# A change to a kernel

A Trainium2 kernel in Tile. Each change is traced through the code before it is run; then its result is given, and at the end why.

## The inputs

From the reference program:

~~~python
kernel_name = 'mk_adj_resnorm_d2_adj_512_b29884'
def setup_inputs(seed: int = 0):
    np.random.seed(seed)
    _w = jnp.asarray
    def _rec_inputs():
        import jax
        import jax.numpy as jnp
        _gk = jax.random.key(seed)
        x = -0.0005207 + 1.001 * jax.random.normal(jax.random.fold_in(_gk, 1), (4096, 512), jnp.float32)
        _a = jax.random.bernoulli(jax.random.fold_in(_gk, 2), 0.0078125, (4096, 4096))
        _af = _a.astype(jnp.float32)
        adj = _af
        return x, adj
    x, adj = _rec_inputs()
    def _L0_gnn_setup():
        import jax, jax.numpy as jnp
        import numpy as np
        N = 4096
        IN = 512
        D = 128
        H = 4
        SLOPE = 0.2
        NEG = -1e+30
        key = jax.random.key(seed)
        ks = jax.random.split(key, 8)
        stdv = 1.0 / np.sqrt(H * D)
        inputs = jax.random.normal(ks[0], (N, IN), jnp.float32)
        adjacency = jax.random.randint(ks[1], (N, N), 0, 2).astype(jnp.float32)
        weight = jax.random.uniform(ks[2], (IN, H * D), jnp.float32, -stdv, stdv)
        weight_u = jax.random.uniform(ks[3], (H, D, 1), jnp.float32, -1.0, 1.0)
        weight_v = jax.random.uniform(ks[4], (H, D, 1), jnp.float32, -1.0, 1.0)
        bias = jax.random.uniform(ks[5], (1, H * D), jnp.float32, -stdv, stdv)
        proj_w = jax.random.normal(ks[6], (IN, H * D), jnp.float32) * 0.02
        proj_b = jnp.zeros((H * D,), jnp.float32)
        return {'inputs': inputs, 'adjacency': adjacency, 'weight': weight, 'weight_u': weight_u, 'weight_v': weight_v, 'bias': bias, 'proj_w': proj_w, 'proj_b': proj_b}
    _L0_gnn_all = _L0_gnn_setup()
    _L0_gnn_in = {k: v for k, v in _L0_gnn_all.items() if k in ('weight', 'weight_u', 'weight_v', 'bias', 'proj_w', 'proj_b', )}
    del _L0_gnn_all
    def _L1_gnn_setup():
        import jax, jax.numpy as jnp
        import numpy as np
        N = 4096
        INPUT_DIM = 512
        KEY_DIM = 64
        OUT_DIM = 512
        N_HEADS = 8
        IDENTITY_BIAS = 0.01
        MASK_VAL = 1e+16
        def _xavier(key, shape, gain=np.sqrt(2.0)):
            std = gain * np.sqrt(2.0 / (shape[-2] + shape[-1]))
            return jax.random.normal(key, shape, dtype=jnp.float32) * np.float32(std)
        key = jax.random.key(seed)
        kx, ka, kk, kq, kv, ko = jax.random.split(key, 6)
        node_matrix = jax.random.normal(kx, (N, INPUT_DIM), dtype=jnp.float32)
        adjacency_matrix = jax.random.bernoulli(ka, 0.01, (N, N)).astype(jnp.float32)
        Wks = _xavier(kk, (N_HEADS, INPUT_DIM, KEY_DIM))
        Wqs = _xavier(kq, (N_HEADS, INPUT_DIM, KEY_DIM))
        Wvs = _xavier(kv, (N_HEADS, INPUT_DIM, KEY_DIM))
        Wo = _xavier(ko, (N_HEADS, KEY_DIM, OUT_DIM))
        return {'node_matrix': node_matrix, 'adjacency_matrix': adjacency_matrix, 'Wks': Wks, 'Wqs': Wqs, 'Wvs': Wvs, 'Wo': Wo}
    _L1_gnn_all = _L1_gnn_setup()
    _L1_gnn_in = {k: v for k, v in _L1_gnn_all.items() if k in ('Wks', 'Wqs', 'Wvs', 'Wo', )}
    del _L1_gnn_all
    return {
        "x": x,
        "adj": adj,
        "L0_gnn_weight": _L0_gnn_in["weight"],
        "L0_gnn_weight_u": _L0_gnn_in["weight_u"],
        "L0_gnn_weight_v": _L0_gnn_in["weight_v"],
        "L0_gnn_bias": _L0_gnn_in["bias"],
        "L0_gnn_proj_w": _L0_gnn_in["proj_w"],
        "L0_gnn_proj_b": _L0_gnn_in["proj_b"],
        "L1_gnn_Wks": _L1_gnn_in["Wks"],
        "L1_gnn_Wqs": _L1_gnn_in["Wqs"],
        "L1_gnn_Wvs": _L1_gnn_in["Wvs"],
        "L1_gnn_Wo": _L1_gnn_in["Wo"],
    }
~~~

## The kernel

This version passes the check below. Parts that the changes do not touch are left out, as marked.

~~~python
from contextlib import ExitStack
import concourse.bass as bass
import concourse.tile as tile
from concourse import mybir
from concourse.masks import make_identity
from concourse._compat import with_exitstack
F32 = mybir.dt.float32
BF16 = mybir.dt.bfloat16
I32 = mybir.dt.int32
F8 = mybir.dt.float8e4
AF = mybir.ActivationFunctionType
ALU = mybir.AluOpType
AX = mybir.AxisListType
DRAM = bass.MemoryType.DRAM
PSUM = bass.MemoryType.PSUM
P = 128
EPS = 1e-5
NEG = -1e30
SLOPE = 0.2
MASK_VAL = 1e16
IDENTITY_BIAS = 0.01
LOWEST = -3.0e38
F_MAX = 40.0
SUM_MIN = 1e-20
SUM_MAX = 1e30
class Later:
    def __init__(self):
        self.n = 0
        self.todo = []
    def at(self, steps, fn):
        self.todo.append((self.n + steps, fn))
    def step(self):
        self.n += 1
        due = [fn for n, fn in self.todo if n <= self.n]
        self.todo = [(n, fn) for n, fn in self.todo if n > self.n]
        for fn in due:
            fn()
    def flush(self):
        while self.todo:
            self.step()
# ... lines 41 to 57 left out
):
    nc = tc.nc
    N, D = x.shape
    H0, D0, _ = weight_u.shape
    H1, _, KD = wks.shape
    NT = N // P
    NG = NT // 4
    KC = D // P
    PW = 1024
    NP = N // PW
    BT = PW // P
    LA = 6
    HP = P // KD
    const = ctx.enter_context(tc.tile_pool(name="gconst", bufs=1))
    small = ctx.enter_context(tc.tile_pool(name="gsmall", bufs=3))
    dram = ctx.enter_context(tc.tile_pool(name="gdram", bufs=1, space=DRAM))
    ident = const.tile([P, P], F32, name="ident")
    make_identity(nc, ident)
    minus_half = const.tile([P, 1], F32, name="minus_half")
    nc.gpsimd.memset(minus_half, -0.5)
    base_d = [dram.tile([P, D], F32, name=f"base_d{i}") for i in range(NT)]
    x1_d = [dram.tile([P, D], F32, name=f"x1_d{i}") for i in range(NT)]
    q_d = [dram.tile([P, KC, 4, P], F32, name=f"q_d{g}") for g in range(NG)]
    def rows(src, g):
        return src[g * 4 * P:(g + 1) * 4 * P, :].rearrange("(t p) d -> p t d", p=P)
    def on_all_partitions(src, n):
        return bass.AP(tensor=src.tensor, offset=src.offset, ap=[[0, P], [1, n]])
    def layernorm(dst, y):
        st = small.tile([P, 6], F32, name="bn_st")
        nc.vector.bn_stats(st, y)
        mv = small.tile([P, 2], F32, name="bn_mv")
        nc.vector.bn_aggr(mv, st)
        ve = small.tile([P, 1], F32, name="bn_ve")
        nc.gpsimd.tensor_scalar(ve, mv[:, 1:2], EPS, None, op0=ALU.add)
        rs = small.tile([P, 1], F32, name="bn_rs")
        nc.gpsimd.tensor_tensor(rs, ve, minus_half, op=ALU.pow)
        nc.vector.tensor_scalar(dst, y, mv[:, 0:1], rs, op0=ALU.subtract, op1=ALU.mult)
    def transpose_group(dst, src, psum, tag):
        for c in range(KC):
            p = psum.tile([P, 4, P], F32, name=tag)
            for t in range(4):
                nc.tensor.transpose(p[:, t, :], src[:, t, c * P:(c + 1) * P], ident)
            if c % 2:
                nc.vector.tensor_copy(dst[:, c, :], p.rearrange("p t r -> p (t r)"))
            else:
                nc.scalar.activation(dst[:, c, :], p.rearrange("p t r -> p (t r)"), AF.Copy)
    def attention(heads, width, values, front, finish, ring, work, psum, copy_engine):
        pending = []
        state = {}
        def drain():
            if pending:
                pending.pop(0)()
        def products(i, h, c, k, pt):
            def go():
                o = state[i]["o"]
                for b in range(4):
                    j = c * BT + k * 4 + b
                    nc.tensor.matmul(o[:, h * width:(h + 1) * width], pt[:, b, :],
                                     values[:, j, h * width:(h + 1) * width],
                                     start=(j == 0), stop=(j == NT - 1))
                if h == heads - 1 and j == NT - 1:
                    s = state.pop(i)
                    finish(i, s["o"], s["nm"], s["sums"])
            return go
        def back(i, h, c):
            s = state[i]
            if h == 0 and c == 0:
                s["o"] = psum.tile([P, heads * width], F32, name="o_ps", bufs=1)
            z = s.pop((h, c))
            nc.scalar.activation(z, z, AF.Exp, bias=s["nm"][:, h:h + 1], scale=1.0,
                                 accum_out=s["sums"][:, h, c:c + 1])
            for k in range(BT // 4):
                p = psum.tile([P, 4, P], F32, name="t_ps", bufs=2)
# ... lines 131 to 133 left out
                pt = work.tile([P, 4, P], F32, name="pt", bufs=3)
# ... lines 135 to 141 left out
        for n in range(len(steps) + LA):
            if n < len(steps):
                i, h, c = steps[n]
                if h == 0 and c == 0:
                    state[i] = {
                        "nm": small.tile([P, heads], F32, name="nm"),
                        "sums": small.tile([P, heads, NP], F32, name="sums"),
                    }
                if c == 0:
                    mx = small.tile([P, NP], F32, name="mx")
                z = ring.tile([P, PW], F32, name="z")
# ... lines 153 to 161 left out
    def one_over_sums(sums, heads):
        total = small.tile([P, heads], F32, name="total")
        nc.vector.tensor_reduce(total, sums, AX.X, ALU.add)
        rinv = small.tile([P, heads], F32, name="rinv")
        nc.vector.reciprocal(rinv, total)
        return rinv
    with tc.tile_pool(name="l0", bufs=1) as l0:
        support = l0.tile([P, NT, D], F32, name="support")
        f1_b = l0.tile([P, H0, N], F32, name="f1_b")
        f2 = l0.tile([P, NT, H0], F32, name="f2")
        with tc.tile_pool(name="l0s", bufs=2) as sp, \
                tc.tile_pool(name="l0sp", bufs=2, space=PSUM) as ps:
            w_sb = sp.tile([P, KC, D], F32, name="w_sb", bufs=1)
            pw_sb = sp.tile([P, KC, D], F32, name="pw_sb", bufs=1)
            uv = sp.tile([P, 2, D], F32, name="uv", bufs=1)
            bb = sp.tile([P, 2, D], F32, name="bb", bufs=1)
            xs = {}
            def load_x(g):
                xs[g] = sp.tile([P, 4, D], F32, name="x_sb")
                nc.sync.dma_start(xs[g], rows(x, g))
# ... lines 182 to 189 left out
            for g in range(NG):
                if g + 1 < NG:
                    load_x(g + 1)
                xg = xs.pop(g)
                xT = sp.tile([P, KC, 4 * P], F32, name="xT")
                transpose_group(xT, xg, ps, "t_ps")
                f1 = sp.tile([P, 4, H0], F32, name="f1")
                for t in range(4):
                    i = 4 * g + t
                    s_ps = ps.tile([P, D], F32, name="s_ps")
# ... lines 200 to 202 left out
                    b_ps = ps.tile([P, D], F32, name="b_ps")
# ... lines 204 to 207 left out
                    for k, f in ((0, f1[:, t, :]), (1, f2[:, i, :])):
                        prod = sp.tile([P, H0, D0], F32, name="prod")
# ... lines 210 to 212 left out
                    base = sp.tile([P, D], F32, name="base")
# ... lines 214 to 216 left out
                for h in range(H0):
                    p = ps.tile([P, 4, P], F32, name="f_ps")
# ... lines 219 to 223 left out
        with tc.tile_pool(name="l0w", bufs=2) as wp, \
                tc.tile_pool(name="l0r", bufs=LA + 2) as ring, \
                tc.tile_pool(name="l0p", bufs=1, space=PSUM) as ps:
            adjs = {}
            bases = {}
            def load_adj(i, c):
                adjs[i, c] = wp.tile([P, PW], F32, name="adj_sb", bufs=NP + 1)
                nc.sync.dma_start(adjs[i, c], adj[i * P:(i + 1) * P, c * PW:(c + 1) * PW])
            def front0(i, h, c, z, m):
                if i == 0 and h == 0:
                    load_adj(0, c)
                if h == 1 and c == 0:
                    bases[i] = wp.tile([P, D], F32, name="y0")
# ... lines 237 to 242 left out
                pen = wp.tile([P, PW], F32, name="pen")
# ... lines 244 to 249 left out
            def finish0(i, o, nm, sums):
                rinv = one_over_sums(sums, H0)
                nc.vector.scalar_tensor_tensor(rinv, nm, -NEG, rinv, op0=ALU.not_equal,
                                               op1=ALU.mult)
                agg = wp.tile([P, H0, D0], F32, name="agg", bufs=1)
                nc.vector.tensor_mul(agg, o.rearrange("p (h d) -> p h d", h=H0),
                                     rinv[:, :, None].to_broadcast([P, H0, D0]))
                y = bases.pop(i)
                nc.vector.tensor_add(y, y, agg.rearrange("p h d -> p (h d)"))
                layernorm(y, y)
                nc.sync.dma_start(x1_d[i], y)
            attention(H0, D0, support, front0, finish0, ring, wp, ps, lambda k: "scalar")
    with tc.tile_pool(name="l1", bufs=1) as l1:
        kT = l1.tile([P, KC, N], F32, name="kT")
        v = l1.tile([P, NT, D], F32, name="v")
        wo_sb = l1.tile([P, KC, D], F32, name="wo_sb")
        nc.scalar.dma_start(wo_sb, wo.rearrange("(c a) k e -> (a k) c e", a=HP))
        with tc.tile_pool(name="l1s", bufs=2) as sp, \
                tc.tile_pool(name="l1sp", bufs=2, space=PSUM) as ps:
            w3 = {}
            for name, src in (("wk", wks), ("wv", wvs), ("wq", wqs)):
                w3[name] = sp.tile([P, KC, H1, KD], F32, name=name, bufs=1)
# ... lines 272 to 276 left out
            def load_x1(g):
                x1s[g] = sp.tile([P, 4, D], F32, name="x1_sb")
                for t in range(4):
                    nc.sync.dma_start(x1s[g][:, t, :], x1_d[4 * g + t])
            load_x1(0)
            for g in range(NG):
                if g + 1 < NG:
                    load_x1(g + 1)
                xT = sp.tile([P, KC, 4 * P], F32, name="x1T", bufs=1)
                transpose_group(xT, x1s.pop(g), ps, "t_ps")
                qg = sp.tile([P, KC, 4 * P], F32, name="q_sb", bufs=1)
                for m in range(KC):
                    k_ps = ps.tile([P, 4 * P], F32, name="k_ps")
# ... lines 290 to 293 left out
                    q_ps = ps.tile([P, 4 * P], F32, name="q_ps")
# ... lines 295 to 299 left out
                for t in range(4):
                    v_ps = ps.tile([P, D], F32, name="v_ps")
# ... lines 302 to 305 left out
        with tc.tile_pool(name="l1w", bufs=2) as wp, \
                tc.tile_pool(name="l1r", bufs=LA + 2) as ring, \
                tc.tile_pool(name="l1p", bufs=1, space=PSUM) as ps:
# ... lines 309 to 311 left out
            def load_q(i):
                qs[i] = wp.tile([P, KC, P], F32, name="qT")
                nc.sync.dma_start(qs[i], q_d[i // 4][:, :, i % 4, :])
            def load_pen(i, c):
                a = wp.tile([P, PW], F32, name="pen_sb", bufs=NP + 1)
                nc.sync.dma_start(a, adj[i * P:(i + 1) * P, c * PW:(c + 1) * PW])
                d = i * P - c * PW
                diag = 0 <= d < PW
                if diag:
                    nc.vector.tensor_tensor(a[:, d:d + P], a[:, d:d + P], ident, op=ALU.max)
                nc.gpsimd.tensor_scalar(a, a, -1.0, MASK_VAL, op0=ALU.add, op1=ALU.mult)
                if diag:
                    nc.vector.scalar_tensor_tensor(a[:, d:d + P], ident, IDENTITY_BIAS,
                                                   a[:, d:d + P], op0=ALU.mult, op1=ALU.add)
                pens[i, c] = a
            def front1(i, h, c, z, m):
                if i == 0 and h == 0:
                    if c == 0:
                        load_q(0)
                    load_pen(0, c)
                if h == 1 and c == 0:
                    x1t[i] = wp.tile([P, D], F32, name="y1")
# ... lines 334 to 337 left out
                s_ps = ps.tile([P, PW], F32, name="s_ps", bufs=2)
# ... lines 339 to 348 left out
            def finish1(i, o, nm, sums):
                rinv = one_over_sums(sums, H1)
                o_sb = wp.tile([P, H1, KD], F32, name="o_sb", bufs=1)
# ... lines 352 to 354 left out
                t_ps = ps.tile([P, KC, P], F32, name="m_ps")
                for c in range(KC):
                    nc.tensor.transpose(t_ps[:, c, :], flat[:, c * P:(c + 1) * P], ident)
                oT = wp.tile([P, KC, P], F32, name="oT", bufs=1)
                nc.vector.tensor_copy(oT, t_ps)
                y_ps = ps.tile([P, D], F32, name="m_ps")
                for c in range(KC):
                    nc.tensor.matmul(y_ps, oT[:, c, :], wo_sb[:, c, :],
                                     start=(c == 0), stop=(c == KC - 1))
                y = x1t.pop(i)
                nc.vector.tensor_add(y, y, y_ps)
                layernorm(y, y)
                nc.sync.dma_start(out[i * P:(i + 1) * P, :], y)
# ... lines 368 to 386 left out
):
    nc = tc.nc
    N, D = x.shape
    H0, D0, _ = weight_u.shape
    H1, _, KD = wks.shape
    NT = N // P
    G = 512
    NG = N // G
    GT = G // P
    KC = D // P
    HP = P // KD
    NP1 = H1 // HP
    CH = 8
    NCH = NT // CH
    W0 = D0 + 1
    W = 1024
    NW = N // W
    WT = W // P
    CJ = 4
    NCJ = NT // CJ
    BK = 3
    MS = 64
    MA = 32
    ctx.enter_context(tc.manual_schedule())
    main = ctx.enter_context(ExitStack())
    const = main.enter_context(tc.tile_pool(name="const", bufs=1))
    small = main.enter_context(tc.tile_pool(name="small", bufs=6))
    dram = main.enter_context(tc.tile_pool(name="dram", bufs=1, space=DRAM))
    ident = const.tile([P, P], F32, name="ident")
    make_identity(nc, ident)
    minus_half = const.tile([P, 1], F32, name="minus_half")
    nc.gpsimd.memset(minus_half, -0.5)
    ones = const.tile([P, KD], F32, name="ones")
    nc.gpsimd.memset(ones, 1.0)
    ident_e = const.tile([P, P], F32, name="ident_e")
    nc.vector.tensor_scalar(ident_e, ident, 1.0100501670841679, None, op0=ALU.mult)
    most = const.tile([P, NG * NP1], F32, name="most")
    total = const.tile([P, NG * NP1], F32, name="total")
    base_d = [dram.tile([P, D], F32, name=f"base_d{i}") for i in range(NT)]
    x1_d = [dram.tile([P, D], F32, name=f"x1_d{i}") for i in range(NT)]
    sup_d = [dram.tile([P, NT, W0], F32, name=f"sup_d{h}") for h in range(H0)]
    fr_d = [dram.tile([2, H0, W], F32, name=f"fr_d{w}") for w in range(NW)]
    adj_d = [[dram.tile([W, CJ * P], BF16, name=f"adj_d{w}_{c}") for c in range(NCJ)]
             for w in range(NW)]
    adjT_d = [[dram.tile([P, CJ, W], F8, name=f"adjT_d{w}_{c}") for c in range(NCJ)]
              for w in range(NW)]
    x1T_d = [dram.tile([P, KC, G], F32, name=f"x1T_d{g}") for g in range(NG)]
    k_d = [[dram.tile([P, 2, G], F32, name=f"k_d{m}_{c}") for c in range(NCH)]
           for m in range(NP1)]
    v_d = [[dram.tile([P, CH, P], F32, name=f"v_d{m}_{c}") for c in range(NCH)]
           for m in range(NP1)]
    q_d = [[dram.tile([P, G], F32, name=f"q_d{m}_{g}") for g in range(NG)]
           for m in range(NP1)]
    def on_all_partitions(src, n):
        return bass.AP(tensor=src.tensor, offset=src.offset, ap=[[0, P], [1, n]])
    def normal_factors(y):
        st = small.tile([P, 6], F32, name="bn_st")
        nc.vector.bn_stats(st, y)
        mv = small.tile([P, 2], F32, name="bn_mv")
        nc.vector.bn_aggr(mv, st)
        ve = small.tile([P, 1], F32, name="bn_ve")
        nc.gpsimd.tensor_scalar(ve, mv[:, 1:2], EPS, None, op0=ALU.add)
        rs = small.tile([P, 1], F32, name="bn_rs")
        nc.gpsimd.tensor_tensor(rs, ve, minus_half, op=ALU.pow)
        nb = small.tile([P, 1], F32, name="bn_nb")
# ... lines 452 to 454 left out
    def count_ok(count):
        ok = small.tile([P, 8], F32, name="ok")
        ends = small.tile([P, 6], F32, name="ends")
        for n, op in ((0, ALU.max), (2, ALU.min)):
            nc.vector.tensor_reduce(ends[:, 2 + n:4 + n],
                                    span[:, :, n:n + 2].rearrange("p g k -> p k g"), AX.X, op)
        nc.vector.tensor_reduce(ends[:, 0:1], total, AX.X, ALU.add)
        nc.vector.tensor_reduce(ends[:, 1:2], most, AX.X, ALU.add)
        for n, (value, limit, op) in enumerate((
                (ends[:, 2:3], F_MAX, ALU.is_le), (ends[:, 3:4], F_MAX, ALU.is_le),
                (ends[:, 4:5], -F_MAX, ALU.is_ge), (ends[:, 5:6], -F_MAX, ALU.is_ge),
                (ends[:, 0:1], SUM_MAX, ALU.is_le), (ends[:, 1:2], 1.0 / SUM_MIN, ALU.is_le))):
            nc.vector.tensor_scalar(ok[:, n:n + 1], value, limit, None, op0=op)
        all_ok = small.tile([P, 1], F32, name="all_ok")
        nc.vector.tensor_reduce(all_ok, ok[:, 0:6], AX.X, ALU.min)
        nc.tensor.matmul(count, all_ok, ones[:, 0:1], start=True, stop=True)
        nc.vector.tensor_copy(counted, count)
    def wait_by_tile(name, bufs, **kw):
        return tc.tile_pool(name=name, bufs=bufs, reuse_waits="tile", **kw)
    span = const.tile([P, NG, 4], F32, name="span")
    counted = const.tile([1, 1], I32, name="counted")
    right = main.enter_context(ExitStack())
    xp = right.enter_context(tc.tile_pool(name="xp", bufs=2, space=PSUM, side="right"))
    later = Later()
    with tc.tile_pool(name="l0", bufs=NG) as l0, \
            tc.tile_pool(name="l0t", bufs=NCJ) as adjT_p, \
            tc.tile_pool(name="l0w", bufs=2) as wp, \
            tc.tile_pool(name="op", bufs=6, space=PSUM) as op:
        LA = 3
# ... lines 484 to 488 left out
        def narrow(w, c):
            if w:
                token = small.tile([P, 1], F32, name="token")
                nc.vector.memset(token, 0.0)
                seen = small.tile([P, 1], F32, name="seen")
                nc.gpsimd.tensor_copy(seen, token)
            nc.gpsimd.dma_start(adj_d[w][c],
                                adj[w * W:(w + 1) * W, c * CJ * P:(c + 1) * CJ * P])
        def turn_in0(w, c):
            stage[w, c] = adjT_p.tile([P, CJ, W], BF16, name="stage", bufs=2)
            nc.sync.dma_start_transpose(stage[w, c], adj_d[w][c])
        def shrink(w, c, k):
            if k == 0:
                adjT[w, c] = pools[w % 2][0].tile([P, CJ, W], F8, name="adjT", bufs=NCJ)
            nc.scalar.activation(adjT[w, c][:, k, :], stage[w, c][:, k, :], AF.Copy,
                                 saturate=False)
        def keep(w, c):
            nc.sync.dma_start(adjT_d[w][c], adjT[w, c])
        def values(n, g):
            sup[n, g] = pools[n % 2][1].tile([P, GT, W0], F32, name="sup_t", bufs=NG)
            return sup[n, g]
        def load_fr(w, h):
            fr_t[w, h] = wp.tile([P, 2, W], F32, name="fr_t")
            src = fr_d[w]
            nc.sync.dma_start(
                fr_t[w, h],
                bass.AP(tensor=src.tensor, offset=src.offset + h * W,
                        ap=[[0, P], [H0 * W, 2], [1, W]]))
        def front(w, h, j):
            fr = fr_t[w, h]
            if j % 2 == 0:
                z = wp.tile([P, 2, W], F8, name="z")
# ... lines 521 to 524 left out
                az = wp.tile([P, 2, W], F8, name="az")
# ... lines 526 to 529 left out
            p = wp.tile([P, W], F32, name="p", bufs=LA + 1)
# ... lines 531 to 534 left out
        with tc.tile_pool(name="l0s", bufs=2) as sp:
            w_sb = [sp.tile([P, D], F32, name=f"w_sb{c}", bufs=1) for c in range(KC)]
            pw_sb = [sp.tile([P, D], F32, name=f"pw_sb{c}", bufs=1) for c in range(KC)]
            uv = sp.tile([P, 2, D], F32, name="uv", bufs=1)
            bb = sp.tile([P, 2, D], F32, name="bb", bufs=1)
            xs = {}
            def load_x(g):
                for t in range(GT):
                    i = g * GT + t
                    xs[i] = sp.tile([P, D], F32, name="x_sb", bufs=3 * GT)
                    nc.sync.dma_start(xs[i], x[i * P:(i + 1) * P, :])
# ... lines 546 to 555 left out
            def factors(g, s4):
                t0, t1 = g * GT, (g + 1) * GT
                a = sp.tile([P, GT, H0], F32, name="aj")
                nc.scalar.activation(a, fs[g][:, 0], AF.Exp)
                dj[g] = l0.tile([P, GT, H0], F32, name="dj")
                nc.scalar.activation(dj[g], fs[g][:, 0], AF.Exp, scale=SLOPE - 1.0)
                fr = sp.tile([P, 2, H0, GT], F32, name="fr")
# ... lines 563 to 577 left out
                def rest():
                    p = op.tile([P, G], F32, name="o_ps")[0:2 * H0 * GT, 0:P]
                    nc.tensor.transpose(p, fr.rearrange("p k h t -> p (k h t)"), ident)
                    row = sp.tile([2 * H0 * GT, P], F32, name="fr_row")
                    nc.vector.tensor_copy(row, p)
                    r0 = g * G % W
                    nc.sync.dma_start(
                        fr_d[g * G // W][:, :, r0:r0 + G].rearrange(
                            "k h (t r) -> (k h) t r", r=P), row)
# ... lines 587 to 597 left out
            def turn_x(g, c):
                if c == 0:
                    xTs[g] = sp.tile([P, KC, G], F32, name="xT")
                p = xp.tile([P, GT, P], F32, name="x_ps")
                for t in range(GT):
                    nc.tensor.transpose(p[:, t, :], xs[g * GT + t][:, c * P:(c + 1) * P], ident)
                dst = xTs[g][:, c, :]
                if c % 2:
                    nc.vector.tensor_copy(dst, p.rearrange("p t r -> p (t r)"))
                else:
                    nc.scalar.activation(dst, p.rearrange("p t r -> p (t r)"), AF.Copy)
            for c in range(KC):
                turn_x(0, c)
            for g in range(NG):
                xg = [xs[g * GT + t] for t in range(GT)]
                xT = xTs.pop(g)
                if g == 0:
                    nc.gpsimd.tensor_add(bb[:, 0, :], bb[:, 0, :], bb[:, 1, :])
                for t in range(GT):
                    nc.gpsimd.tensor_tensor(xg[t], xg[t], bb[:, 0, :], op=ALU.add)
                fs[g] = l0.tile([P, 2, GT, H0], F32, name="f")
                s4 = sp.tile([P, GT, H0, W0], F32, name="s4")
                for t in range(GT):
                    i = g * GT + t
                    if t == 1 and g + 2 < NG:
                        load_x(g + 2)
                    for fn in beside.get(i, []):
                        fn()
                    s_ps = op.tile([P, G], F32, name="o_ps")
                    for c in range(KC):
                        nc.tensor.matmul(s_ps, xT[:, c, t * P:(t + 1) * P], w_sb[c],
                                         start=(c == 0), stop=(c == KC - 1))
                    if g + 1 < NG and t == GT - 1:
                        turn_x(g + 1, t)
                    b_ps = op.tile([P, G], F32, name="o_ps")
                    for c in range(KC):
                        nc.tensor.matmul(b_ps, xT[:, c, t * P:(t + 1) * P], pw_sb[c],
                                         start=(c == 0), stop=(c == KC - 1))
                    if g + 1 < NG and t < GT - 1:
                        turn_x(g + 1, t)
                    nc.scalar.activation(s4[:, t, :, 0:D0],
                                         s_ps.rearrange("p (h d) -> p h d", h=H0), AF.Copy)
                    for k in range(2):
                        prod = sp.tile([P, H0, D0], F32, name="prod")
# ... lines 642 to 645 left out
                    base = sp.tile([P, D], F32, name="base", bufs=4)
# ... lines 647 to 652 left out
        wk = turn_p.tile([P, KC, H1, KD], F32, name="wk", bufs=1)
        xTs = {}
        def load_w(dst, src, c):
            nc.sync.dma_start(dst[:, c], src[:, c * P:(c + 1) * P, :].rearrange("h p k -> p h k"))
        def load_xT(g):
            xTs[g] = turn_p.tile([P, KC, G], F32, name="xT1")
            nc.sync.dma_start(xTs[g], x1T_d[g])
        with wait_by_tile("l0v", 2) as vp:
            pools[1] = vp, vp
            def beside_unit(w, h, j):
                n = w * H0 + h
                if j == 2 * LA and n + 1 < len(passes):
                    w1, h1 = passes[n + 1]
                    load_fr(w1, h1)
# ... lines 667 to 669 left out
                if w + 1 < NW:
                    for c in range(NCJ):
# ... lines 672 to 677 left out
                        for k in range(CJ):
                            if u == 58 + 9 * c + 4 * k // 3:
                                shrink(w + 1, c, k)
                elif u % 4 == 0 and NT <= u < NT + 4 * KC:
                    load_w(wk, wks, (u - NT) // 4)
                elif h == H0 - 1 and j in (NT // 2, NT // 2 + CJ):
                    load_xT((j - NT // 2) // CJ)
            def finish(w, h, o):
                if h == 0:
                    agg_t[w] = turn_p.tile([P, WT, H0, D0], F32, name="agg", bufs=1)
                rinv = {}
                def invert(k):
                    width = min(BK, WT - k * BK)
                    den = small.tile([P, BK], F32, name="den")
                    nc.vector.tensor_scalar(den[:, 0:width], o[k][:, 0:width, D0], 1e-30, None,
                                            op0=ALU.max)
                    rinv[k] = small.tile([P, BK], F32, name="rinv")
                    nc.vector.reciprocal(rinv[k][:, 0:width], den[:, 0:width])
                def divide(t):
                    k, b = t // BK, t % BK
                    nc.scalar.activation(agg_t[w][:, t, h, :], o[k][:, b, 0:D0], AF.Copy,
                                         scale=rinv[k][:, b:b + 1])
# ... lines 700 to 706 left out
            def add_base(w, t):
                nc.gpsimd.dma_start(agg_t[w][:, t].rearrange("p h d -> p (h d)"),
                                    base_d[w * WT + t], accum_op=ALU.add)
            def close(w, t):
                i = w * WT + t
                y = agg_t[w][:, t].rearrange("p h d -> p (h d)")
                rs, nb = normal_factors(y)
                def normalise():
                    nc.scalar.activation(y, y, AF.Identity, bias=nb, scale=rs)
                    nc.sync.dma_start(x1_d[i], y)
                later.at(6, normalise)
                later.at(8 if w + 1 < NW else 11, lambda: turn(y, i))
            def turn(y, i):
                p = xp.tile([P, KC, P], F32, name="x_ps")
                for c in range(KC):
                    nc.tensor.transpose(p[:, c, :], y[:, c * P:(c + 1) * P], ident)
                later.at(2, lambda: turned(p, i))
            def turned(p, i):
                x1T = turn_p.tile([P, KC, P], F32, name="x1T", bufs=4)
                nc.scalar.activation(x1T, p, AF.Copy)
                nc.sync.dma_start(x1T_d[i // GT][:, :, i % GT * P:(i % GT + 1) * P], x1T)
            for n, (w, h, j) in enumerate(steps):
                if n + LA < len(steps):
                    beside_unit(*steps[n + LA])
                    front(*steps[n + LA])
                if j == 0:
                    o_t[w, h] = [op.tile([P, G], F32, name="o_ps")[:, 0:BK * W0].rearrange(
                        "p (b d) -> p b d", b=BK) for _ in range((WT + BK - 1) // BK)]
                o = o_t[w, h]
                p = p_t.pop((w, h, j))
                s = sup[w * H0 + h, j // GT][:, j % GT, :]
                for t in range(WT):
                    nc.tensor.matmul(o[t // BK][:, t % BK, :], p[:, t * P:(t + 1) * P], s,
                                     start=(j == 0 and t % BK == 0), stop=(j == NT - 1),
                                     skip_group_check=True)
                if j == NT - 1:
                    finish(w, h, o_t.pop((w, h)))
                later.step()
            for _ in range(4 + WT):
                later.step()
    with wait_by_tile("l1", 1) as l1, wait_by_tile("l1a", 2) as lp, \
            wait_by_tile("l1p", 3, space=PSUM) as ps:
        wo_sb = l1.tile([P, KC, D], F32, name="wo_sb")
        nc.scalar.dma_start(wo_sb, wo.rearrange("(c a) k e -> (a k) c e", a=HP))
        kt, vt, qt, at, mdt, pt, pw, q_sum, o_t, o_sb, on_t = ({} for _ in range(11))
        def load_adjT(w, c):
            at[w, c] = lp.tile([P, CJ, W], F8, name="adjT1", bufs=NCJ + 3)
            nc.sync.dma_start(at[w, c], adjT_d[w][c])
        def mask(g, j):
            r = g * G % W
            return at[g * G // W, j // CJ][:, j % CJ, r:r + G]
        def finish_md(g, t):
            if t == 0:
                mdt[g] = lp.tile([P, GT, G], F32, name="md", bufs=1)
            nc.scalar.activation(mdt[g][:, t, :], mask(g, g * GT + t), AF.Copy)
            d = mdt[g][:, t, t * P:(t + 1) * P]
            nc.vector.tensor_tensor(d, d, ident_e, op=ALU.max)
        def load_kv(g, m, c):
            kt[g, m, c] = lp.tile([P, 2 * G], F32, name="k_sb", bufs=3)
            nc.sync.dma_start(kt[g, m, c], k_d[m][c].rearrange("p a r -> p (a r)"))
            vt[g, m, c] = lp.tile([P, CH, P], F32, name="v_sb", bufs=3)
            nc.sync.dma_start(vt[g, m, c], v_d[m][c])
        def load_q(g, m):
            qt[g, m] = lp.tile([P, G], F32, name="q_sb")
            nc.sync.dma_start(qt[g, m], q_d[m][g])
        def score(g, m, j):
            s = ps.tile([P, HP, G], F32, name="s_ps")
            a = j % CH * P
            k = kt[g, m, j // CH]
            for c in range(0, P, MS):
                for e in range(HP):
                    r = slice(e * KD, (e + 1) * KD)
                    nc.tensor.matmul(s[c:c + MS, e, :], k[r, a + c:a + c + MS],
                                     qt[g, m][r, :], start=True, stop=True)
            return s
        first = {}
        with wait_by_tile("l1s", 2) as sp:
            wq = sp.tile([P, KC, H1, KD], F32, name="wq", bufs=1)
            wv = sp.tile([P, KC, H1, KD], F32, name="wv", bufs=1)
            for dst, src in ((wq, wqs), (wv, wvs)):
                for c in range(KC):
                    load_w(dst, src, c)
            wk, wq, wv = (w.rearrange("p c h k -> p c (h k)") for w in (wk, wq, wv))
            def keys_or_queries(g, w, dst):
                for m in range(0, NP1, 2):
                    s = ps.tile([P, HP, G], F32, name="s_ps")
                    for n in range(2):
                        for c in range(KC):
                            nc.tensor.matmul(s[:, n, :], w[:, c, (m + n) * P:(m + n + 1) * P],
                                             xTs[g][:, c, :], start=(c == 0), stop=(c == KC - 1))
                    kq = sp.tile([P, HP, G], F32, name="kq")
                    if w is wk:
                        nc.vector.tensor_copy(kq, s)
                    else:
                        nc.scalar.activation(kq, s, AF.Copy, scale=float(KD) ** -0.5)
                    for n in range(2):
                        nc.sync.dma_start(dst[m + n][g // 2][:, g % 2, :] if w is wk
                                          else dst[m + n][g], kq[:, n, :])
                    later.step()
                    later.step()
            def all_values(g):
                vg = sp.tile([P, GT, D], F32, name="vg")
                for t in range(0, GT, 2):
                    at_end = g == NG - 1 and t == GT - 2
                    if at_end:
                        for n in range(3):
                            first[n] = score(0, 0, n)
                            nc.scalar.activation(first[n], first[n], AF.Exp)
                        v2 = [xp.tile([P, GT, P], F32, name="x_ps").rearrange("p t r -> p (t r)")
                              for _ in range(2)]
                    else:
                        v2 = ps.tile([P, HP, G], F32, name="s_ps")
                        v2 = [v2[:, n, :] for n in range(2)]
                    for n in range(2):
                        for c in range(KC):
                            nc.tensor.matmul(v2[n], xTs[g][:, c, (t + n) * P:(t + n + 1) * P],
                                             wv[:, c, :], start=(c == 0), stop=(c == KC - 1))
                    nc.scalar.activation(vg[:, t, :], v2[0], AF.Copy)
                    if at_end:
                        nc.scalar.activation(vg[:, t + 1, :], v2[1], AF.Copy)
                    else:
                        nc.vector.tensor_copy(vg[:, t + 1, :], v2[1])
                    later.step()
                    later.step()
                for m in range(NP1):
                    nc.sync.dma_start(v_d[m][g // 2][:, g % 2 * GT:(g % 2 + 1) * GT, :],
                                      vg[:, :, m * P:(m + 1) * P])
            keys_or_queries(0, wk, k_d)
            keys_or_queries(1, wk, k_d)
            for g in range(NG):
                if g and g + 1 < NG:
                    load_xT(g + 1)
                if g == NG - 3:
                    load_adjT(0, 0)
                    load_adjT(0, 1)
                    load_q(0, 0)
                    load_kv(0, 0, 0)
                if g == NG - 2:
                    for c in range(2, NCJ):
                        load_adjT(0, c)
                if g == NG - 1:
                    for t in range(GT):
                        finish_md(0, t)
                if g > 1:
                    keys_or_queries(g, wk, k_d)
                keys_or_queries(g, wq, q_d)
                all_values(g)
                xTs.pop(g)
            later.flush()
        right.close()
        with wait_by_tile("l1w", 2) as wp, wait_by_tile("l1o", 1, space=PSUM) as op:
            NB = 3
            later = Later()
            pairs = [(g, m) for g in range(NG) for m in range(NP1)]
            units = [(g, m, j) for g, m in pairs for j in range(NT)]
            index = {u: n for n, u in enumerate(units)}
            def loads(u):
                n = index[u]
                g, m, j = u
                if j % CH == 0:
                    if n + CH < len(units):
                        g1, m1, j1 = units[n + CH]
                        if j1 == 0:
                            load_q(g1, m1)
                        load_kv(g1, m1, j1 // CH)
                if m == NP1 - 1 and (g + 1) * G % W == 0 and g + 1 < NG and j % CJ == 0:
                    for c in ((0, 1) if j == 0 else (j // CJ + 1,) if j // CJ + 1 < NCJ else ()):
                        load_adjT((g + 1) * G // W, c)
                if m == 0 and g and j // GT == g - 1:
                    finish_md(g, j % GT)
            def scores(g, m, j):
                loads((g, m, j))
                return first[index[g, m, j]] if index[g, m, j] in first else score(g, m, j)
            def weigh(g, m, j, s):
                if index[g, m, j] not in first:
                    nc.scalar.activation(s, s, AF.Exp)
                p = wp.tile([P, HP, G], F32, name="p1", bufs=18)
                keep = mdt[g][:, j % GT, :] if j // GT == g else mask(g, j)
                nc.vector.tensor_tensor(p, s, keep[:, None, :].to_broadcast([P, HP, G]),
                                        op=ALU.mult)
                pt[g, m, j] = pw[g, m, j] = p
            def kind(g, m, i):
                if i == 0:
                    return None
                if i % 4 == 3 or (g, m) == pairs[-1] and i >= NT // 2 - 4:
                    return nc.vector
                return nc.gpsimd
            def add_up(g, m, j):
                if j % 2 == 0:
                    return
                a, b = pt.pop((g, m, j - 1)), pt.pop((g, m, j))
                who = kind(g, m, j // 2)
                def first():
                    q_sum[g, m] = wp.tile([P, HP, G], F32, name="q_sum")
                    nc.gpsimd.tensor_tensor(q_sum[g, m], a, b, op=ALU.add)
                def join():
                    if who is nc.vector:
                        nc.vector.tensor_tensor(a, a, b, op=ALU.add)
                    else:
                        nc.gpsimd.dma_start(a, b, accum_op=ALU.add)
                def add():
                    q = q_sum[g, m]
                    nc.gpsimd.tensor_tensor(q, q, a, op=ALU.add)
                if who is None:
                    later.at(1, first)
                    return
                later.at(2, join)
                if (g, m, j) == units[-1]:
                    last_sum.append(a)
                else:
                    later.at(3 if who is nc.vector else 5, add)
            last_sum = []
            def products(g, m, j):
                if j == 0:
                    o_t[g, m] = op.tile([P, 2, G], F32, name="o1_ps")
                o = o_t[g, m]
                p = pw.pop((g, m, j))
                v = vt[g, m, j // CH]
                for n in range(2):
                    r = slice(n * MS, (n + 1) * MS)
                    for e in range(HP):
                        c = slice(e * KD, (e + 1) * KD)
                        nc.tensor.matmul(o[c, n, :], v[r, j % CH, c], p[r, e, :],
                                         start=(j == 0), stop=(j == NT - 1))
            def all_sums(qs, s):
                for n, q in enumerate(qs):
                    for c in range(0, P, MA):
                        nc.tensor.matmul(s[c:c + MA, :], ones[:, 0:MA], q[:, c // KD, :],
                                         start=(n == 0), stop=(n == len(qs) - 1))
            def divide(g, m, s):
                if m == 0:
                    on_t[g] = wp.tile([P, NP1, G], F32, name="on")
                n = index[g, m, 0] // NT
                den = wp.tile([P, G], F32, name="den1", bufs=1)
                nc.scalar.activation(den, s, AF.Copy, accum_out=total[:, n:n + 1])
                r = wp.tile([P, G], F32, name="r1", bufs=1)
                def invert(t):
                    a = slice(t * P, (t + 1) * P)
                    nc.vector.reciprocal(r[:, a], den[:, a])
                def rest():
                    nc.scalar.activation(den, r, AF.Copy, accum_out=most[:, n:n + 1])
                    nc.gpsimd.tensor_tensor(on_t[g][:, m, :], o_sb.pop((g, m)), r, op=ALU.mult)
                for t in range(GT):
                    later.at(1 + t, lambda t=t: invert(t))
                later.at(GT + 2, rest)
            def divide_at_once(g, m, s):
                n = index[g, m, 0] // NT
                r = wp.tile([P, G], F32, name="r1", bufs=1)
                o = o_sb.pop((g, m))
                for t in range(GT):
                    a = slice(t * P, (t + 1) * P)
                    nc.vector.reciprocal(r[:, a], s[:, a])
                    nc.vector.tensor_tensor(on_t[g][:, m, a], o[:, a], r[:, a], op=ALU.mult)
                for src, sums in ((s, total), (r, most)):
                    den = wp.tile([P, G], F32, name="den1", bufs=1)
                    nc.scalar.activation(den, src, AF.Copy, accum_out=sums[:, n:n + 1])
            def project(g, t, s, ms=range(NP1)):
                for m in ms:
                    nc.tensor.matmul(s, on_t[g][:, m, t * P:(t + 1) * P], wo_sb[:, m, :],
                                     start=(m == 0), stop=(m == NP1 - 1))
            def load_y(g, t):
                y_t[g, t] = wp.tile([P, D], F32, name="y1", bufs=5)
                nc.sync.dma_start(y_t[g, t], x1_d[g * GT + t])
            def close1(g, t, s, wait=4):
                i = g * GT + t
                y = y_t.pop((g, t))
                nc.vector.tensor_tensor(y, y, s, op=ALU.add)
                rs, nb = normal_factors(y)
                def normalise():
                    nc.scalar.activation(y, y, AF.Identity, bias=nb, scale=rs)
                    nc.sync.dma_start(out[i * P:(i + 1) * P, :], y)
                later.at(wait, normalise)
            per_pair = [list(range(j, min(j + NB, NT))) for j in range(0, NT, NB)]
            n_short = 6
            ends = [NB * n - (n > n_short) for n in range(len(per_pair) + 1)]
            last_pair = [list(range(a, b)) for a, b in zip(ends, ends[1:])]
            tiles = [(g, t) for g in range(NG) for t in range(GT)]
            last, y_t = [], {}
            def step(batch, extra_sum, extra_tile, wait=4):
                got = [scores(*u) for u in batch]
                if extra_tile and extra_tile not in y_t:
                    load_y(*extra_tile)
                if extra_sum or extra_tile:
                    extra = ps.tile([P, HP, G], F32, name="s_ps")
                if extra_sum:
                    all_sums([q_sum.pop(extra_sum)], extra[:, 0, :])
                if extra_tile:
                    project(*extra_tile, extra[:, 1, :])
                for u, su in zip(batch, got):
                    weigh(*u, su)
                if extra_tile:
                    close1(*extra_tile, extra[:, 1, :], wait)
                if extra_sum:
                    divide(*extra_sum, extra[:, 0, :])
                for u in batch:
                    add_up(*u)
                for g, m, j in last:
                    products(g, m, j)
                for g, m, j in last:
                    if j == NT - 1:
                        o_sb[g, m] = wp.tile([P, G], F32, name="o_sb")
                        o = o_t.pop((g, m))
                        nc.scalar.activation(o_sb[g, m], o[:, 0, :], AF.Copy)
                        nc.vector.tensor_tensor(o_sb[g, m], o_sb[g, m], o[:, 1, :], op=ALU.add)
                last[:] = batch
                later.step()
            for n, (g, m) in enumerate(pairs):
                for js in per_pair if n + 1 < len(pairs) else last_pair:
                    whole = len(js) == NB
                    step([(g, m, j) for j in js],
                         None if whole or n < 1 else pairs[n - 1],
                         None if whole or n < NP1 + 1 else tiles[n - NP1 - 1])
            for t in tiles[-5:]:
                load_y(*t)
            step([], None, None)
            later.step()
            step([], None, tiles[-5], 2)
            y_ps = ps.tile([P, HP, G], F32, name="s_ps")
            den_ps = ps.tile([P, HP, G], F32, name="s_ps")
            o_ps = op.tile([P, 2, G], F32, name="o1_ps")
            y_ps = [y_ps[:, 0, :], y_ps[:, 1, :], o_ps[:, 0, :], o_ps[:, 1, :]]
            project(*tiles[-4], y_ps[0], range(NP1 - 1))
            all_sums([q_sum.pop(pairs[-1]), last_sum[0]], den_ps[:, 0, :])
            for n in range(1, GT):
                project(*tiles[n - GT], y_ps[n], range(NP1 - 1))
            divide_at_once(*pairs[-1], den_ps[:, 0, :])
            for n in range(GT):
                project(*tiles[n - GT], y_ps[n], [NP1 - 1])
            for n in range(GT):
                close1(*tiles[n - GT], y_ps[n], 1)
                if n == 0:
                    count_ok(den_ps[0:1, 1, 0:1])
                later.step()
            later.flush()
    number = nc.values_load(counted[0:1, 0:1], min_val=0, max_val=P)
    main.close()
    with tc.If(number < P):
        general_layers(tc, x, adj, weight, weight_u, weight_v, bias, proj_w, proj_b, wks, wqs,
                       wvs, wo, out)
_INS = ['x', 'adj', 'L0_gnn_weight', 'L0_gnn_weight_u', 'L0_gnn_weight_v', 'L0_gnn_bias',
        'L0_gnn_proj_w', 'L0_gnn_proj_b', 'L1_gnn_Wks', 'L1_gnn_Wqs', 'L1_gnn_Wvs', 'L1_gnn_Wo']
_OUTS = [((4096, 512), 'float32')]
def kernel(**inputs):
    import numpy as _np
    import concourse.bacc as _bacc
    import concourse.tile as _tile
    from concourse import mybir as _mybir
    from concourse.bass_utils import run_bass_kernel_spmd as _run
    nc = _bacc.Bacc("TRN2", target_bir_lowering=False, num_devices=1)
    arrays, args = {}, []
    for name in _INS:
        a = _np.ascontiguousarray(inputs[name])
        arrays[f"in_{name}_dram"] = a
        args.append(nc.dram_tensor(f"in_{name}_dram", a.shape, _mybir.dt.from_np(a.dtype), kind="ExternalInput").ap())
    for i, (shape, dtype) in enumerate(_OUTS):
        dt = _mybir.dt.from_np(_np.dtype(dtype))
        args.append(nc.dram_tensor(f"out_{i}_dram", shape, dt, kind="ExternalOutput").ap())
    with _tile.TileContext(nc) as tc:
        tile_gat_then_masked_attention(tc, *args)
    r = _run(nc, [arrays], core_ids=[0])
    got = tuple(r.results[0][f"out_{i}_dram"] for i in range(len(_OUTS)))
    return got[0]
~~~

## The check

Each version is built for the chip and then run in the instruction-level simulator with its race detector on. The run must end, and the outputs must be finite and agree with the reference within bounds. A version can fail by a data race, a semaphore race, a deadlock, NaN or inf, wrong values, a read of memory that it has not written, or a refusal by the build. The simulator fills memory that was never written with NaN and refuses most reads of bytes that still belong to an earlier tile. Tile gives a tile its slot at its first write; tiles of one tag take their slots in the order in which the code first writes them, while other ready work may be reordered; a deadlock over slots is found when the kernel is built. The race detector takes semaphore waits and drains, with what follows from them, as order. Queue order serves between TensorE's matmuls and transposes, except in the row-tile case below; on another engine it does not order a compute instruction's write after an earlier compute instruction's read, whatever the distance. It also counts as data races, when nothing orders them, two engines on one PSUM bank and 32-partition quadrant, reads included; two matmuls from different row tiles of one tiling mode into one bank and quadrant; and two Pool instructions in which different Q7 cores both read or both write the same 16 partitions, the cores being counted from each operand's start partition. A wait on an engine's compute instruction covers its earlier compute instructions. Most reads of SBUF or PSUM bytes last written under another tensor's name are refused, padding included.

## Change 1, to the kernel above

~~~diff
--- before.py
+++ after.py
@@ -911,7 +911,7 @@
                     later.at(1, first)
                     return
                 later.at(2, join)
-                if (g, m, j) == units[-1]:
+                if (g, m) == pairs[-1] and j // 2 >= NT // 2 - 3:
                     last_sum.append(a)
                 else:
                     later.at(3 if who is nc.vector else 5, add)
@@ -977,7 +977,7 @@
                     nc.sync.dma_start(out[i * P:(i + 1) * P, :], y)
                 later.at(wait, normalise)
             per_pair = [list(range(j, min(j + NB, NT))) for j in range(0, NT, NB)]
-            n_short = 6
+            n_short = 4
             ends = [NB * n - (n > n_short) for n in range(len(per_pair) + 1)]
             last_pair = [list(range(a, b)) for a, b in zip(ends, ends[1:])]
             tiles = [(g, t) for g in range(NG) for t in range(GT)]
@@ -1026,15 +1026,14 @@
             o_ps = op.tile([P, 2, G], F32, name="o1_ps")
             y_ps = [y_ps[:, 0, :], y_ps[:, 1, :], o_ps[:, 0, :], o_ps[:, 1, :]]
             project(*tiles[-4], y_ps[0], range(NP1 - 1))
-            all_sums([q_sum.pop(pairs[-1]), last_sum[0]], den_ps[:, 0, :])
-            for n in range(1, GT):
-                project(*tiles[n - GT], y_ps[n], range(NP1 - 1))
+            all_sums([q_sum.pop(pairs[-1])] + last_sum, den_ps[:, 0, :])
             divide_at_once(*pairs[-1], den_ps[:, 0, :])
             for n in range(GT):
+                if n + 1 < GT:
+                    project(*tiles[n + 1 - GT], y_ps[n + 1], range(NP1 - 1))
                 project(*tiles[n - GT], y_ps[n], [NP1 - 1])
-            for n in range(GT):
                 close1(*tiles[n - GT], y_ps[n], 1)
-                if n == 0:
+                if n == 1:
                     count_ok(den_ps[0:1, 1, 0:1])
                 later.step()
             later.flush()
~~~

### Trace

1. Hunks in order.
 - `add_up`: the test for `last_sum.append(a)` widens from the last unit to `(g, m) == pairs[-1] and j // 2 >= NT // 2 - 3`. It touches `p1` tiles and `q_sum`.
 - `n_short = 6` becomes 4, which alters `ends` and `last_pair`: where the short batch, with its extra sum and tile, falls.
 - Tail: `all_sums` takes `[q_sum] + last_sum`. The partial projections for `n` = 1..3 move into the loop after `divide_at_once`. `close1` joins the same loop, and `count_ok` moves from n == 0 to n == 1. It touches `y_ps`, `den_ps`, `o_ps`, `y1` and the small tiles.

2. Constants: N = 4096, NT = 32, G = 512, NG = 8, GT = 4, HP = 2, NP1 = 4, 32 pairs, NB = 3. `per_pair` has 11 batches, the last being [30, 31]. New `ends` = 0,3,6,9,12,14,17,20,23,26,29,32. There are 11 batches covering all 32 units once; batch 4 = [12, 13] is the only one shorter than 3. So `whole` is false exactly once, and pair 30's sum and tile 26 are each handled once.

3. PSUM in the short step: 2 scores plus `extra` = 3 `s_ps` tiles, against bufs=3 (two banks each, 6 banks), plus `o1_ps` with 2. Full steps use 3 scores and no extra. The count stays within 8 banks.

4. Is pair 30's `q_sum` complete when `all_sums` pops it earlier? Let T be the step of batch [30, 31] of pair 30; last-pair batches are T+1..T+11. An `at(k)` registered in step s fires at the end of step s+k-1. For pair 30, i = 14 (j = 29, step T-1, Pool) adds at the end of T+3. i = 15 (vector) adds at the end of T+2. The pop is at T+5. i = 13 (j = 27, T-2, gpsimd) ends at T+2. All adds are emitted before the pop, so no stale closure finds a missing key.

5. Is `divide` for pair 30 finished in time? It registers `invert` at 1..4 and `rest` at 6, from T+5: `rest` fires at the end of T+10. `o_sb[30]` is made in step T+1. The tail's `project(*tiles[-4], ..., range(NP1 - 1))` reads `on_t[7]` for m = 0..2 after T+14, so m = 2 is written first. `r1` and `den1` have bufs=1, and `divide_at_once` allocates them after `rest` has been emitted. No slot cycle there.

6. Tile 26 is (6, 2). `on_t[6]` was completed through pair 27, whose divide came in pair 28, three pairs ago. The y1 tile closes at the end of T+8, before the five `load_y` calls after T+11; bufs=5 holds 27..31.

7. `p1` rotation, bufs=18. A Pool-joined even tile 2i has its last use in `add`, at the end of s+4, where s is the step of 2i+1. If 2i was weighed in s-1, tile 2i+18 is weighed no earlier than s+5, since 18 tiles take at least six steps. A short batch only lengthens that window. Example: tile 12, s = T+5, add at the end of T+9; tile 30 is weighed at T+11. The held `a` tiles are j = 26, 28, 30; their successors 44 and up do not exist. Slots close.

8. Does every pair of units enter the denominator once? On the last pair `add_up` acts on odd j: i = 13, 14, 15 go to `last_sum`. i = 0 creates `q_sum`; i = 1..12 register `add`. Latest adds: i = 10 (j = 21, batch 20-22, T+8, Pool) at the end of T+12; i = 12 (j = 25, T+9, vector) at the end of T+11; i = 9 (j = 19, T+7) at the end of T+11. The pop is after T+14, so every add has run. 13 sums plus 3 gives 16 pairs, 32 units.

9. Are the three `a` tiles joined before PE reads them? `join` fires at `at(2)`: i = 13 at the end of T+11; i = 14 and 15 at the end of T+12, in `step([], None, None)`. All three use `nc.vector`, since i >= 12. Products of the last batch, which read the unjoined `a`, are emitted inside T+12 before `later.step()`. The order is products, join, `all_sums`; the tiles carry these dependencies as semaphores across PE and DVE.

10. `all_sums` with four sources: for n = 0 each of the four 32-column tiles starts its own quadrant of `den_ps` bank 0; n = 1, 2 accumulate, n = 3 stops. The Trainium skill (PSUM page) states that first_mm clears bits per bank and quadrant, so start in quadrant 1 leaves quadrant 0's sum alone. K is 128 rows each time, so no two row tiles meet. Shapes `[P, HP, G]` sliced at `c // KD` match for `q_sum` and `a`.

11. Interleaved projections. n = 0: tile 29 partial into `y_ps[1]`, then m = 3 for tile 28 into `y_ps[0]`, close 28. n = 1: tile 30 partial into `y_ps[2]`, finish 29. n = 2: tile 31 partial into `y_ps[3]`, finish 30. n = 3: finish 31. Each bank gets start at m = 0 and stop at m = 3, once. Could DVE reading `y_ps[0]` collide with PE? `[:, 0, :]` is 512 fp32 = 2 KiB, one bank; PE is then in the next bank or in `o_ps`. A PE m = 3 write and its DVE reader share a bank but are a read-after-write pair of one tile, which carries a wait.

12. First-write order. `y_ps` then `den_ps` are first written in code order, taking two of three `s_ps` slots with `extra` of tile 27 in the third. `o_ps` is now first written at n = 1; the last pair's `o1_ps` was evacuated in T+12, and nothing else uses that tag. No inversion.

13. `count_ok` at n == 1: its reduces read `total` and `most`, whose last columns are written in `divide_at_once`, before the loop. The matmul writes `den_ps[0:1, 1, 0:1]`, bank 1 of that tile, while the denominator is in bank 0. Could the queues wait in a ring? PE waits for DVE's `all_ok`; DVE waits for ACT's `most`; ACT's `most` waits for reciprocals emitted earlier on DVE. Later PE work (tile 31) is needed only by later closes. No ring.

14. `divide_at_once` writes `on_t[7][:, 3, a]`; the moved partials read m = 0..2 only. Small tiles, bufs=6: `rs` and `nb` of tile 27 live through one further `close1` (tile 28). `normal_factors` is partly left out but unchanged.

15. Loads: on the last pair j = 8 falls in batch 6-8 and j = 16 in 14-16; chunk 3 takes chunk 0's slot, whose last product (j = 7) was emitted at T+4, before T+6. That is in order.

16. Weighing: the riskiest new access is PE reading three `last_sum` tiles, the last two joined at the end of T+12. It is closed by `later.at(2, join)` being flushed by `step([], None, None)` before `all_sums`. Next comes the earlier `q_sum` pop, closed with adds ending at T+3 against T+5. No fault was found; the forecast is that it passes.

Verdict before the run: it passes the check (chance of passing: 90 in 100).

### Result

The version deadlocked.

~~~text
DeadlockException: Deadlock detected!
Tile den1_25163 (needed by I-25164, InstActivation from kernel.py::941) is waiting for a slot of tag 'den1' (without tag= or offset=, a tile's tag is its name) of pool 'l1w' (bufs=1); all of that tag's slots are held by den1_24937.
Tile s_ps_25198 (needed by I-25199, InstMatmult from kernel.py::779) is waiting for a slot of tag 's_ps' (without tag= or offset=, a tile's tag is its name) of pool 'l1p' (bufs=3); all of that tag's slots are held by s_ps_25136, s_ps_25184, s_ps_25189.
If the tiles on a line above must be live at the same time, raise bufs= for their tag or give some of them another tag.
[cut]
~~~

## Trying a fix

`den1` has one slot. By line number, `den1_25163` is the tile that `divide` makes for pair 30; `den1_24937` is pair 29's, made in step T, the step of pair 30's [30, 31]. Its last user, `rest`, is registered with `later.at(GT + 2, rest)`, so it is emitted at the end of T+5. `n_short = 4` puts pair 30's `divide` at batch [12, 13], inside T+5 and before that `later.step()`. The new first write therefore waits for a release that comes behind it. The sum then stays unread in `extra`, likely `s_ps_25136`; `s_ps_25184` and `s_ps_25189` match the next batch's first two scores, and `s_ps_25198` its third. The message is cut there. A repair must put `divide` at T+6 or later. Other pairs stand 11 steps apart and the tail comes later, so only `n_short` needs mending; a second buffer would cost SBUF.

~~~diff
--- before.py
+++ after.py
@@ -978,5 +978,5 @@
                 later.at(wait, normalise)
             per_pair = [list(range(j, min(j + NB, NT))) for j in range(0, NT, NB)]
-            n_short = 4
+            n_short = 5
             ends = [NB * n - (n > n_short) for n in range(len(per_pair) + 1)]
             last_pair = [list(range(a, b)) for a, b in zip(ends, ends[1:])]
~~~

The short batch becomes [15, 16] in T+6, one step after `rest` of pair 29 is emitted, so `den1` is free in program order. Pair 30's own `rest` ends at T+11, before the tail. Tile 26 normalises by the end of T+9, before the five `load_y` calls; `p1` keeps its 18-tile window, and no space is added. Batches from 17 on are unchanged. The remaining risk is a fault in the rearranged tail that the deadlock hid. Chance of passing: 90 in 100.

The patched version passed the check.

The pass confirms that pair 30's `divide` at T+6 clears the slot cycle and that the rearranged tail holds in the check; the patched version was not run on a chip. It cures the fault, adds no wait, and gives up one step of the earlier placement. "A repair must put `divide` at T+6 or later" is too strong: `rest` one step sooner breaks the cycle too, untested here.

## Why change 1 failed

The deciding rule comes from the code and the message: under `tc.manual_schedule()`, a bufs=1 tile must have its last use issued before its successor's first write when both are on the same engine. Both uses here are ScalarE activations, so the new write waits for a slot that only a later activation frees. Before the change, `n_short = 6` put the call at T+7, two steps after `rest`.

On a chip. The build stops while the instructions are being ordered, so no program exists and nothing reaches a chip.

The trace in hindsight. Step 5 went wrong. It found `rest` of pair 30 at the end of T+10 and concluded "No slot cycle there". It compared that divide only with its successor, `divide_at_once`, and not with its predecessor, pair 29's divide.

Step 2 had the batch list needed to see that gap shrink from seven steps to five, but checked only coverage of the units. Step 3 counted `s_ps` slots without asking whether their readers could run.

Step 4 also misplaces j = 27: batch [27, 28, 29] is T-1, so its Pool add comes at the end of T+3, not T+2. That still precedes T+5.

To carry over. When a change moves a call that allocates a bufs=1 tile and defers its last use by a fixed number of steps, count the gap to the previous call as well as to the next, and check whether the deferred use is issued before or after the new tile's first write within the same step.
